# A change to a kernel

A Trainium2 kernel in Tile for eight cores. Each change is traced through the code before it is run; then its result is given, and at the end why.

## The inputs

From the reference program:

~~~python
kernel_name = 'mk_pixart_seq_d1_seqx_r2_87c654'
~~~

The reference program's inputs, by name, type and shape, before any split over the cores:

~~~text
x: bfloat16 [16, 224, 512]
cond_1024: bfloat16 [16, 512]
ctx_1024: bfloat16 [16, 750, 512]
L0_xcond_W_mod: bfloat16 [512, 3072]
L0_xcond_b_mod: bfloat16 [3072]
L0_xcond_W_qkv: bfloat16 [512, 1536]
L0_xcond_b_qkv: bfloat16 [1536]
L0_xcond_W_proj: bfloat16 [512, 512]
L0_xcond_b_proj: bfloat16 [512]
L0_xcond_W_qc: bfloat16 [512, 512]
L0_xcond_b_qc: bfloat16 [512]
L0_xcond_W_kvc: bfloat16 [512, 1024]
L0_xcond_b_kvc: bfloat16 [1024]
L0_xcond_W_cproj: bfloat16 [512, 512]
L0_xcond_b_cproj: bfloat16 [512]
L0_xcond_W_mlp1: bfloat16 [512, 2048]
L0_xcond_b_mlp1: bfloat16 [2048]
L0_xcond_W_mlp2: bfloat16 [2048, 512]
L0_xcond_b_mlp2: bfloat16 [512]
~~~

## The kernel

This version passes the check below.

~~~python
import concourse.bass as bass
import concourse.tile as tile
from concourse import mybir
from concourse.masks import make_identity
from concourse.replica_groups import get_cc_xor_peer_info
BF = mybir.dt.bfloat16
F32 = mybir.dt.float32
AF = mybir.ActivationFunctionType
OP = mybir.AluOpType
PRE = "L0_xcond_"
R8 = ("core_a", "core_b", "hbm")
GROUPS = [list(range(8))]
N = 224
S = 750
KT = 125
HD = 32
SC = HD ** -0.5
def input_shard_spec():
    return {
        "x": (R8, None, None),
        "ctx_1024": (R8, None, None),
        PRE + "W_mod": (None, R8),
        PRE + "b_mod": (R8,),
    }
def kernel(tc, ins, outs):
    nc = tc.nc
    out = outs[0]
    w = {k[len(PRE):]: v for k, v in ins.items() if k.startswith(PRE)}
    x_in, c_in, ctx_in = ins["x"], ins["cond_1024"], ins["ctx_1024"]
    V, A, G, T = nc.vector, nc.scalar, nc.gpsimd, nc.tensor
    ET = mybir.EngineType
    with tc.tile_pool(name="per", bufs=1) as P, \
            tc.tile_pool(name="ov", bufs=1) as OV, \
            tc.tile_pool(name="wk", bufs=2) as K, \
            tc.tile_pool(name="pt", bufs=1) as PTP, \
            tc.psum_pool(name="psS", bufs=2) as psS, \
            tc.psum_pool(name="psO", bufs=1) as psO, \
            tc.psum_pool(name="psD", bufs=3) as psD:
        gated = []
        def load(dst, src, gate=True):
            i = nc.sync.dma_start(out=dst, in_=src)
            if gate:
                gated.append(i)
        c16 = OV.tile([16, 512], BF, name="c16", offset=49152)
        load(c16[:], c_in[:, :], False)
        Wmod = OV.tile([128, 4, 384], BF, name="Wmod", offset=49152 + 1024)
        load(Wmod[:], w["W_mod"][:, :].rearrange("(kc p) n -> p kc n", p=128), False)
        rows = P.tile([35, 128], BF, name="rows")
        r128 = lambda ap: ap.rearrange("(r p) -> r p", p=128)
        A.dma_start(out=rows[32:35, :], in_=r128(w["b_mod"][:]))
        A.dma_start(out=rows[0:4, :], in_=r128(w["b_qkv"][0:512]))
        A.dma_start(out=rows[4:8, :], in_=r128(w["b_qkv"][1024:1536]))
        A.dma_start(out=rows[8:12, :], in_=r128(w["b_qc"][:]))
        A.dma_start(out=rows[12:16, :], in_=r128(w["b_kvc"][512:1024]))
        A.dma_start(out=rows[16:32, :], in_=r128(w["b_mlp1"][:]))
        ctx_sb = [[OV.tile([KT, 3, 512], BF, name=f"ctx{b}{h}", offset=6144 * b + 3072 * h) for h in range(2)] for b in range(2)]
        def load_ctx(b, h, gate):
            load(ctx_sb[b][h][:], ctx_in[b, :, :].rearrange("(p t) d -> p t d", t=6)[:, 3 * h:3 * h + 3, :], gate)
        x_sb = [P.tile([128, 2, 512], BF, name=f"x_sb{b}") for b in range(2)]
        def load_x(b, gate):
            load(x_sb[b][:, 0, :], x_in[b, 0:128, :], gate)
            load(x_sb[b][:, 1, :], x_in[b, 96:224, :], gate)
        def wload(name, c0, c1, offset=None, gate=True):
            kin = w[name].shape[0] // 128
            if offset is None:
                t = P.tile([128, kin, c1 - c0], BF, name=f"w_{name}{c0}")
            else:
                t = OV.tile([128, kin, c1 - c0], BF, name=f"w_{name}{c0}", offset=offset)
            load(t[:], w[name][:, c0:c1].rearrange("(kc p) n -> p kc n", p=128), gate)
            return t
        load_ctx(0, 0, False)
        load_ctx(0, 1, False)
        Wkc = wload("W_kvc", 0, 512, 24576, False)
        load_x(0, False)
        Wqk = wload("W_qkv", 0, 1024, 32768)
        Wv = wload("W_qkv", 1024, 1536, 32768 + 8192)
        Wvc = wload("W_kvc", 512, 1024, 24576 + 4096)
        load_x(1, True)
        Wproj = wload("W_proj", 0, 512)
        brow = P.tile([128, 3, 512], BF, name="brow")
        for i, n in enumerate(("b_proj", "b_cproj", "b_mlp2")):
            load(brow[:, i, :], w[n][:].partition_broadcast(128))
        Wqc = wload("W_qc", 0, 512)
        load_ctx(1, 0, True)
        load_ctx(1, 1, True)
        Wcproj = wload("W_cproj", 0, 512)
        Wm1 = wload("W_mlp1", 0, 2048)
        Wm2 = wload("W_mlp2", 0, 512)
        ident = P.tile([128, 128], BF, name="ident")
        make_identity(nc, ident[:])
        mhalf = P.tile([128, 4], F32, name="mhalf")
        V.memset(mhalf[:], -0.5)
        ones = P.tile([128, 1], BF, name="ones")
        V.memset(ones[:], 1.0)
        rdall = P.tile([128, 16, 8], F32, name="rdall")
        tasks, avail = [], {}
        def add(name, cost, needs, fn, lat=900):
            tasks.append((name, cost, needs, fn, lat))
        clk = {"pe": 0, "act": 0}
        def run_tasks():
            todo = list(tasks)
            tasks.clear()
            while todo:
                best = None
                for i, (name, cost, needs, fn, lat) in enumerate(todo):
                    if any(n not in avail for n in needs):
                        continue
                    t = max([avail[n] for n in needs], default=0)
                    if best is None or t < best[0]:
                        best = (t, i)
                    if t <= clk["pe"]:
                        best = (t, i)
                        break
                assert best is not None, [x[0] for x in todo][:5]
                name, cost, needs, fn, lat = todo.pop(best[1])
                clk["pe"] = max(clk["pe"], best[0]) + cost
                fn()
                avail.setdefault(name, clk["pe"] + lat)
        def rstd_nmr(mv, n, np_):
            ve = K.tile([128, n], F32, name="ve", tag=f"ve{n}", bufs=4)
            rs = K.tile([128, n], F32, name="rs", tag=f"rs{n}", bufs=6)
            nm = K.tile([128, n], F32, name="nm", tag=f"nm{n}", bufs=6)
            V.tensor_scalar(out=ve[:np_], in0=mv[:np_, :, 1], scalar1=1e-6, scalar2=None, op0=OP.add)
            G.tensor_tensor(out=rs[:np_], in0=ve[:np_], in1=mhalf[:np_, :n], op=OP.pow)
            V.scalar_tensor_tensor(out=nm[:np_], in0=mv[:np_, :, 0], scalar=-1.0, in1=rs[:np_], op0=OP.mult, op1=OP.mult)
            return rs, nm
        def stats(src, mv, i, np_):
            st = K.tile([128, 6], F32, name="st", tag="st", bufs=4)
            V.bn_stats(st[:np_], src)
            V.bn_aggr(mv[:np_, i, :], st[:np_])
        def ln_tile(src):
            mv = K.tile([128, 1, 2], F32, name="mv", tag="mv1", bufs=4)
            stats(src, mv, 0, 128)
            rs, nm = rstd_nmr(mv, 1, 128)
            xn = K.tile([128, 512], BF, name="xn", tag="xn", bufs=4)
            V.tensor_scalar(out=xn[:], in0=src, scalar1=rs[:, 0:1], scalar2=nm[:, 0:1], op0=OP.mult, op1=OP.add)
            return xn
        LO = (0, 96)
        WD = (96, 128)
        def transp_tile(xn, t):
            pT = psD.tile([128, 4, 128], BF, name="pT", tag="d")
            for kc in range(4):
                T.transpose(pT[:, kc, 0:WD[t]], xn[:, kc * 128:(kc + 1) * 128], ident[:, 0:WD[t]])
            return pT
        st_ = {}
        def mod_a():
            pt = psD.tile([128, 4, 16], BF, name="pst", tag="d")
            for kc in range(4):
                T.transpose(pt[:, kc, :], c16[:, kc * 128:(kc + 1) * 128], ident[:16, :16])
            th = K.tile([128, 4, 16], F32, name="th", tag="th", bufs=1)
            A.activation(th[:], pt[:], AF.Tanh, scale=0.5)
            sT = P.tile([128, 4, 16], BF, name="sT")
            V.scalar_tensor_tensor(out=sT[:], in0=th[:], scalar=1.0, in1=pt[:], op0=OP.add, op1=OP.mult)
            st_["sT"] = sT
        vecT = P.tile([128, 35], F32, name="vecT")
        bq, bv, bqc, bvc, bm1, bmod = (vecT[:, a:b] for a, b in ((0, 4), (4, 8), (8, 12), (12, 16), (16, 32), (32, 35)))
        mod_src = P.tile([128, 8, 3, 2], F32, name="mod_src")
        modT = P.tile([128, 8, 6], F32, name="modT")
        modS = P.tile([128, 24, 2], F32, name="modS")
        sc1 = P.tile([128, 2, 4, 2], F32, name="sc1")
        def mod_v():
            pv = psD.tile([128, 36], BF, name="psv", tag="d")
            T.transpose(pv[:, 0:35], rows[:], ident[:35, :35])
            V.tensor_copy(vecT[:], pv[:, 0:35])
        def mod_b():
            pm = psD.tile([128, 3, 16], F32, name="psm", tag="d")
            for m in range(3):
                for kc in range(4):
                    T.matmul(pm[:, m, :], lhsT=Wmod[:, kc, m * 128:(m + 1) * 128], rhs=st_["sT"][:, kc, :], start=kc == 0, stop=kc == 3)
            for m in range(3):
                li = V.tensor_scalar(out=mod_src[:, :, m, :], in0=pm[:, m, :].rearrange("p (d b) -> p d b", b=2),
                                     scalar1=0.5, scalar2=bmod[:, m:m + 1], op0=OP.mult, op1=OP.add)
            for g_ in gated:
                tc.add_manual_dep(g_.ins, li.ins.name, mybir.DependencyInfo(mybir.DependencyClass.Sync, mybir.DependencyReason.DATA), reason="the exchange goes first")
            with tc.collective(replica_groups=GROUPS, shared_outs=[modT[:]], sems=1) as cc:
                inc = cc.remote_dma_broadcast_einops(modT[:], mod_src[:].rearrange("p d m b -> p d (m b)"),
                                                     remote_sem=cc.sems[0], rearrange="R P S F -> S P R F")
                cc.wait_inc(cc.sems[0], inc, acquire=[modT[:]])
            V.tensor_copy(modS[:], modT[:].rearrange("p r (m b) -> p (r m) b", b=2))
            V.tensor_scalar(out=sc1[:, 0], in0=modS[:, 4:8, :], scalar1=1.0, scalar2=None, op0=OP.add)
            V.tensor_scalar(out=sc1[:, 1], in0=modS[:, 16:20, :], scalar1=1.0, scalar2=None, op0=OP.add)
        def modulate(pT, dst, b, si, shift0, t):
            for kc in range(4):
                V.tensor_scalar(out=dst[:, kc, LO[t]:LO[t] + WD[t]], in0=pT[:, kc, 0:WD[t]], scalar1=sc1[:, si, kc, b:b + 1],
                                scalar2=modS[:, shift0 + kc, b:b + 1], op0=OP.mult, op1=OP.add)
        x1 = [[P.tile([128, 512], F32, name=f"x1{b}{t}") for t in range(2)] for b in range(2)]
        gate_a = [P.tile([128, 512], BF, name=f"ga{b}") for b in range(2)]
        gate_m = [P.tile([128, 512], BF, name=f"gm{b}") for b in range(2)]
        Wpg = [P.tile([128, 4, 512], BF, name=f"Wpg{b}") for b in range(2)]
        bp = P.tile([128, 2, 512], F32, name="bp")
        def row_bcast(cols, dst):
            rep = K.tile([128, 4, 128], BF, name="rep", tag="rep")
            G.tensor_copy(rep[:], cols.unsqueeze(2).broadcast_to([128, 4, 128]))
            pg = psD.tile([128, 512], F32, name="pg", tag="d")
            for kc in range(4):
                T.matmul(pg[:, kc * 128:(kc + 1) * 128], lhsT=rep[:, kc, :], rhs=ident[:], start=True, stop=True)
            V.tensor_copy(dst, pg[:])
        def vproj(bvcol, W, i):
            rep = K.tile([128, 4, 128], BF, name="rep", tag="rep")
            G.tensor_copy(rep[:], bvcol.unsqueeze(2).broadcast_to([128, 4, 128]))
            pb = psD.tile([128, 512], F32, name="pb", tag="d")
            for kc in range(4):
                T.matmul(pb[:], lhsT=rep[:, kc, :], rhs=W[:, kc, :], start=kc == 0, stop=kc == 3)
            V.tensor_tensor(out=bp[:, i, :], in0=pb[:], in1=brow[:, i, :], op=OP.add)
        def gate_task(b):
            row_bcast(modS[:, 8:12, b], gate_a[b][:])
            for kc in range(4):
                G.tensor_tensor(out=Wpg[b][:, kc, :], in0=Wproj[:, kc, :], in1=gate_a[b][:], op=OP.mult)
        def x1_init(b):
            gb = K.tile([128, 512], F32, name="gb", tag="gb", bufs=1)
            G.tensor_tensor(out=gb[:], in0=gate_a[b][:], in1=bp[:, 0, :], op=OP.mult)
            for t in range(2):
                G.tensor_tensor(out=x1[b][t][:], in0=x_sb[b][:, t, :], in1=gb[:], op=OP.add)
        ctxT = [OV.tile([128, 4, S], BF, name=f"ctxT{b}", offset=12288 + 6016 * b) for b in range(2)]
        kcT = [P.tile([128, 4, S], BF, name=f"kcT{b}") for b in range(2)]
        vc = [P.tile([KT, 6, 16, 33], BF, name=f"vc{b}") for b in range(2)]
        cns = {}
        def ctx_norm(b):
            G.memset(vc[b][:, :, :, 32:33], 1.0)
            for h in range(2):
                mv = K.tile([128, 3, 2], F32, name="mvc", tag="mvc")
                for j in range(3):
                    stats(ctx_sb[b][h][:, j, :], mv, j, KT)
                rs, nm = rstd_nmr(mv, 3, KT)
                for j in range(3):
                    t = h * 3 + j
                    cn = K.tile([128, 512], BF, name="cn", tag="cn", bufs=6)
                    if b == 0 and j == 1:
                        A.activation(cn[:KT], ctx_sb[b][h][:, j, :], AF.Identity, bias=nm[:KT, j:j + 1], scale=rs[:KT, j:j + 1])
                    else:
                        e = V if b == 0 and j == 2 else G
                        e.tensor_scalar(out=cn[:KT], in0=ctx_sb[b][h][:, j, :], scalar1=rs[:KT, j:j + 1], scalar2=nm[:KT, j:j + 1], op0=OP.mult, op1=OP.add)
                    cns[b, t] = cn
        def copy_on(b):
            return A.copy if b == 0 else V.tensor_copy
        def ctx_T(b, t):
            pT = psD.tile([128, 4, 128], BF, name="pcT", tag="d")
            for kc in range(4):
                T.transpose(pT[:, kc, 0:KT], cns[b, t][:KT, kc * 128:(kc + 1) * 128], ident[:KT, :KT])
            copy_on(b if t % 2 else 1)(ctxT[b][:, :, t * KT:(t + 1) * KT], pT[:, :, 0:KT])
        def ctx_k(b, m, hf):
            pk = psD.tile([128, 375], F32, name="pk", tag="d")
            for kc in range(4):
                T.matmul(pk[:], lhsT=Wkc[:, kc, m * 128:(m + 1) * 128], rhs=ctxT[b][:, kc, hf * 375:(hf + 1) * 375], start=kc == 0, stop=kc == 3)
            copy_on(b if m < 2 else 1)(kcT[b][:, m, hf * 375:(hf + 1) * 375], pk[:])
        def ctx_v(b, t):
            pv_ = psD.tile([KT, 512], F32, name="pvv", tag="d")
            for kc in range(4):
                T.matmul(pv_[:], lhsT=ctxT[b][:, kc, t * KT:(t + 1) * KT], rhs=Wvc[:, kc, :], start=kc == 0, stop=kc == 3)
            V.tensor_copy(vc[b][:, t, :, 0:32], pv_[:].rearrange("p (h d) -> p h d", d=32))
        hT = [OV.tile([128, 4, N], BF, name=f"hT{b}", offset=45056 + 1792 * b) for b in range(2)]
        qT = [P.tile([128, 4, N], BF, name=f"qT{b}") for b in range(2)]
        kT = [P.tile([128, 4, N], BF, name=f"kT{b}") for b in range(2)]
        v1 = [P.tile([112, 2, 16, 33], BF, name=f"v1{b}") for b in range(2)]
        xns = {}
        def x_norm(b):
            G.memset(v1[b][:, :, :, 32:33], 1.0)
            for t in range(2):
                xns[b, t] = ln_tile(x_sb[b][:, t, :])
        def x_T(b, t):
            modulate(transp_tile(xns[b, t], t), hT[b], b, 0, 0, t)
        def proj_T(dst, W, col0, src, bias, mp):
            pq = psD.tile([128, 2, N], F32, name="pq", tag="d")
            for j in range(2):
                c0 = col0 + (mp * 2 + j) * 128
                for kc in range(4):
                    T.matmul(pq[:, j, :], lhsT=W[:, kc, c0:c0 + 128], rhs=src[:, kc, :], start=kc == 0, stop=kc == 3)
            if bias is None:
                V.tensor_copy(dst[:, mp * 2:mp * 2 + 2, :], pq[:])
            else:
                V.tensor_tensor(out=dst[:, mp * 2:mp * 2 + 2, :], in0=pq[:],
                                in1=bias[:, mp * 2:mp * 2 + 2].unsqueeze(2).broadcast_to([128, 2, N]), op=OP.add)
        def self_v(b, t):
            pv_ = psD.tile([112, 512], F32, name="pv1", tag="d")
            for kc in range(4):
                T.matmul(pv_[:], lhsT=hT[b][:, kc, t * 112:(t + 1) * 112], rhs=Wv[:, kc, :], start=kc == 0, stop=kc == 3)
            V.tensor_copy(v1[b][:, t, :, 0:32], pv_[:].rearrange("p (h d) -> p h d", d=32))
        qcT = [P.tile([128, 4, N], BF, name=f"qcT{b}") for b in range(2)]
        operands = {("s", b): (qT[b], kT[b], v1[b], 112, 2) for b in range(2)}
        operands.update({("c", b): (qcT[b], kcT[b], vc[b], KT, 6) for b in range(2)})
        ats, pos = {}, {}
        def normalise(po, at, g, rd):
            V.reciprocal(rd.rearrange("p (t h) -> p t h", h=4), po[:, :, :, 32])
            V.tensor_tensor(out=at[:, :, g * 128:(g + 1) * 128].rearrange("p t (h d) -> p t h d", d=32), in0=po[:, :, :, 0:32],
                            in1=rd.rearrange("p (t h) -> p t h", h=4).unsqueeze(3).broadcast_to([128, 2, 4, 32]), op=OP.mult)
        def at_tile(kind, b):
            ats[kind, b] = K.tile([128, 2, 512], BF, name="at", tag="at")
            return ats[kind, b]
        def scores(kind, b, g, r):
            q, k, vv, kt, nkt = operands[kind, b]
            sp = [psS.tile([128, 2, 512], F32, name="sp", tag="sp") for _ in range(2)]
            for c in range(2):
                for h in range(4):
                    T.matmul(sp[h // 2][:kt, h % 2, c * N:(c + 1) * N],
                             lhsT=k[h * 32:(h + 1) * 32, g, (2 * r + c) * kt:(2 * r + c + 1) * kt],
                             rhs=q[h * 32:(h + 1) * 32, g, :], start=True, stop=True)
            pts = []
            for hp in range(2):
                PT = PTP.tile([128, 2, 2 * N], BF, name="PT", tag="PT", bufs=5)
                A.activation(PT[:kt], sp[hp][:kt, :, 0:2 * N], AF.Exp, scale=SC)
                pts.append(PT)
            return pts
        def values(kind, b, g, r, pts):
            q, k, vv, kt, nkt = operands[kind, b]
            if r == 0:
                pos[0] = psO.tile([128, 2, 4, 33], F32, name="po", tag="po")
                if g == 0:
                    at_tile(kind, b)
            po = pos[0]
            first = r == 0
            for h in range(4):
                for c in range(2):
                    for t in range(2):
                        T.matmul(po[:, t, h, :], lhsT=pts[h // 2][:kt, h % 2, c * N + t * 96:c * N + t * 96 + 128],
                                 rhs=vv[:, 2 * r + c, g * 4 + h, :], start=first,
                                 stop=(r == nkt // 2 - 1 and c == 1), skip_group_check=True)
                        first = False
            if r == nkt // 2 - 1:
                normalise(po, ats[kind, b], g, rdall[:, (4 if kind == "c" else 0) + b * 8 + g, :])
                avail[f"at{kind}{b}{g}"] = clk["pe"] + 1300
        def add_attention(kind, b, after):
            rounds = operands[kind, b][4] // 2
            hold = {}
            n = rounds * 4
            for i in range(n + 1):
                g, r = divmod(i, rounds)
                needs = list(after) if i == 0 else []
                if i < n:
                    needs += [f"q{kind}{b}{g // 2}"] + ([f"ks{b}{g // 2}"] if kind == "s" else [f"kc{b}{g}", f"kc{b}{g}a"])
                if i:
                    needs += [f"E{kind}{b}{i - 1}"]
                    rp = (i - 1) % rounds
                    needs += [f"v{kind}{b}{2 * rp}", f"v{kind}{b}{2 * rp + 1}"]
                def fn(i=i, g=g, r=r):
                    pts = None
                    if i < n:
                        pts = scores(kind, b, g, r)
                        clk["act"] = max(clk["act"], clk["pe"] - 400) + 1650
                        avail[f"E{kind}{b}{i}"] = clk["act"] + 150
                    if i:
                        gp, rp = divmod(i - 1, rounds)
                        values(kind, b, gp, rp, hold.pop(i - 1))
                    hold[i] = pts
                add(f"A{kind}{b}{i}", 450 * (i < n) + 400 * (i > 0), needs, fn, 0)
            return [f"A{kind}{b}{n}"]
        aTs, qns = {}, {}
        def at_T(kind, b, g):
            if g == 0:
                aTs[kind, b] = K.tile([128, 4, N], BF, name="aT", tag="aT")
            pT = psD.tile([128, N], BF, name="paT", tag="d")
            at = ats[kind, b]
            for t in range(2):
                T.transpose(pT[:, LO[t]:LO[t] + WD[t]], at[:, t, g * 128:(g + 1) * 128], ident[:, 0:WD[t]])
            V.tensor_copy(aTs[kind, b][:, g, :], pT[:])
        def out_proj(aT, W, dst, t):
            pp = psD.tile([128, 512], F32, name="pp", tag="d")
            for kc in range(4):
                T.matmul(pp[:], lhsT=aT[:, kc, t * 96:t * 96 + 128], rhs=W[:, kc, :], start=kc == 0, stop=kc == 3)
            V.tensor_tensor(out=dst[:], in0=pp[:], in1=dst[:], op=OP.add)
        def mid_proj(b, t):
            out_proj(aTs["s", b], Wpg[b], x1[b][t], t)
            xns["m", b, t] = ln_tile(x1[b][t][:])
            G.tensor_tensor(out=x1[b][t][:], in0=x1[b][t][:], in1=bp[:, 1, :], op=OP.add)
        def mid_T(b, t):
            if t == 0:
                qns[b] = K.tile([128, 4, N], BF, name="qn", tag="qn")
            pT = transp_tile(xns["m", b, t], t)
            V.tensor_copy(qns[b][:, :, LO[t]:LO[t] + WD[t]], pT[:, :, 0:WD[t]])
        h2T = [OV.tile([128, 4, N], BF, name=f"h2T{b}", offset=1792 * b) for b in range(2)]
        hid = [OV.tile([128, 16, N], BF, name=f"hid{b}", offset=32768 + 7168 * b) for b in range(2)]
        gbm = [P.tile([128, 512], F32, name=f"gbm{b}") for b in range(2)]
        def gatem_task(b):
            row_bcast(modS[:, 20:24, b], gate_m[b][:])
            G.tensor_tensor(out=gbm[b][:], in0=gate_m[b][:], in1=brow[:, 2, :], op=OP.mult)
        def post_proj(b, t):
            out_proj(aTs["c", b], Wcproj, x1[b][t], t)
            xns["p", b, t] = ln_tile(x1[b][t][:])
            G.tensor_tensor(out=x1[b][t][:], in0=x1[b][t][:], in1=gbm[b][:], op=OP.add)
        def post_T(b, t):
            modulate(transp_tile(xns["p", b, t], t), h2T[b], b, 1, 12, t)
        phs = {}
        def mlp1(b, mp):
            if mp % 2 == 0:
                phs[0] = psS.tile([128, 2, 512], F32, name="ph", tag="sp")
            for j in range(2):
                m = mp * 2 + j
                ph = phs[0][:, mp % 2, j * N:(j + 1) * N]
                for kc in range(4):
                    T.matmul(ph, lhsT=Wm1[:, kc, m * 128:(m + 1) * 128], rhs=h2T[b][:, kc, :], start=kc == 0, stop=kc == 3)
                A.activation(hid[b][:, m, :], ph, AF.Gelu_apprx_tanh, bias=bm1[:, m:m + 1])
        ys = [[OV.tile([128, 512], BF, name=f"ys{b}{t}", offset=49152 + 2048 * b + 1024 * t) for t in range(2)] for b in range(2)]
        def mlp2(b, t):
            py = psD.tile([128, 512], F32, name="py", tag="d")
            for kc in range(16):
                T.matmul(py[:], lhsT=hid[b][:, kc, t * 96:t * 96 + 128], rhs=Wm2[:, kc, :], start=kc == 0, stop=kc == 15)
            yt = OV.tile([128, 512], F32, name=f"yt{b}{t}", offset=47104)
            V.tensor_tensor(out=yt[:], in0=py[:], in1=gate_m[b][:], op=OP.mult)
            V.tensor_tensor(out=ys[b][t][:], in0=yt[:], in1=x1[b][t][:], op=OP.add)
        ext = dict(L_c=2300, L_rows=2500, L_mod=3800, L_wkc=7200, mod=12000, L_wqk=13500, L_wv=15000, L_wvc=16500, L_x1=17500, L_wp=19000,
                   L_br=20000, L_wqc=21500, L_ctx1=24000, L_wcp=25500, L_wm=35000)
        avail.update(ext)
        for t in range(6):
            avail[f"cn0{t}"] = 6500 + 700 * t
        avail["xn0"] = 11500
        def add_mid(b):
            for g in range(4):
                add(f"aTs{b}{g}", 140, [f"ats{b}{g}"], lambda g=g: at_T("s", b, g), 400)
            for t in range(2):
                add(f"mp{b}{t}", 1050, [f"aTs{b}{g}" for g in range(4)] + [f"wpg{b}", f"x1i{b}", "bp1"], lambda t=t: mid_proj(b, t), 3200)
            for t in range(2):
                add(f"mT{b}{t}", 270, [f"mp{b}{t}"], lambda t=t: mid_T(b, t), 500)
            for mp in range(2):
                add(f"qc{b}{mp}", 920, [f"mT{b}0", f"mT{b}1", "L_wqc"], lambda mp=mp: proj_T(qcT[b], Wqc, 0, qns[b], bqc, mp))
        def add_post(b):
            for g in range(4):
                add(f"aTc{b}{g}", 140, [f"atc{b}{g}"], lambda g=g: at_T("c", b, g), 400)
            for t in range(2):
                add(f"pp{b}{t}", 1050, [f"aTc{b}{g}" for g in range(4)] + [f"gm{b}", "L_wcp"], lambda t=t: post_proj(b, t), 3200)
            for t in range(2):
                add(f"pT{b}{t}", 270, [f"pp{b}{t}"], lambda t=t: post_T(b, t), 900)
        def add_qkv(b):
            for t in range(2):
                add(f"xT{b}{t}", 270, ["xn0" if b == 0 else "x_norm1", "mod"], lambda t=t: x_T(b, t), 900)
            h = [f"xT{b}0", f"xT{b}1"]
            for mp in range(2):
                add(f"qs{b}{mp}", 920, h + ["L_wqk"], lambda mp=mp: proj_T(qT[b], Wqk, 0, hT[b], bq, mp))
                add(f"ks{b}{mp}", 920, h + ["L_wqk"], lambda mp=mp: proj_T(kT[b], Wqk, 512, hT[b], None, mp))
                if mp == 0:
                    for t in range(2):
                        add(f"vs{b}{t}", 1050, h + ["L_wv"], lambda t=t: self_v(b, t))
        def add_ctx_T(b):
            for t in range(6):
                add(f"cT{b}{t}", 270, [f"cn0{t}" if b == 0 else "ctx_norm1"], lambda t=t: ctx_T(b, t), 600)
        def add_k(b, ms):
            for m in ms:
                for hf in range(2):
                    add(f"kc{b}{m}" if hf else f"kc{b}{m}a", 770, [f"cT{b}{t}" for t in range(3 * hf, 3 * hf + 3)] + ["L_wkc"],
                        lambda m=m, hf=hf: ctx_k(b, m, hf))
        def add_v(b):
            for t in range(6):
                add(f"vc{b}{t}", 1050, [f"cT{b}{t}", "L_wvc"], lambda t=t: ctx_v(b, t))
        with tc.manual_schedule(engines={ET.PE, ET.Activation}):
            add("mod_a", 200, ["L_c"], mod_a, 600)
            add("mod_v", 60, ["L_rows"], mod_v, 300)
            add("mod_b", 700, ["mod_a", "mod_v", "L_mod"], mod_b, 300)
            run_tasks()
            ctx_norm(0)
            x_norm(0)
            after = []
            for kind, b in (("s", 0), ("s", 1), ("c", 0), ("c", 1)):
                after = add_attention(kind, b, after)
            for kind, b in (("s", 0), ("s", 1), ("c", 0), ("c", 1)):
                (add_mid if kind == "s" else add_post)(b)
            add_ctx_T(0)
            add_qkv(0)
            add_k(0, range(1))
            add("x_norm1", 0, ["L_x1", "qs00"], lambda: x_norm(1), 2500)
            add("bp0", 1050, ["L_wp", "L_br"], lambda: vproj(bv, Wproj, 0), 800)
            add("wpg0", 300, ["mod", "L_wp"], lambda: gate_task(0), 5500)
            add("x1i0", 0, ["bp0", "wpg0"], lambda: x1_init(0), 3500)
            add_v(0)
            add_k(0, range(1, 4))
            add_qkv(1)
            add("bp1", 1050, ["L_wcp", "L_br"], lambda: vproj(bvc, Wcproj, 1), 800)
            add("wpg1", 300, ["mod", "L_wp"], lambda: gate_task(1), 5500)
            add("x1i1", 0, ["bp0", "wpg1"], lambda: x1_init(1), 3500)
            add("ctx_norm1", 0, ["L_ctx1"], lambda: ctx_norm(1), 4000)
            add("gm0", 300, ["mod", "L_br"], lambda: gatem_task(0), 1500)
            add("gm1", 300, ["mod", "L_br"], lambda: gatem_task(1), 1500)
            add_ctx_T(1)
            add_k(1, range(1))
            add_v(1)
            add_k(1, range(1, 4))
            for b in range(2):
                for mp in range(8):
                    add(f"m1{b}{mp}", 920, [f"pT{b}0", f"pT{b}1", "L_wm", "Ac112"], lambda b=b, mp=mp: mlp1(b, mp))
            run_tasks()
            every = OV.tile([128, 4, 8, 512], BF, name="every", offset=0)
            for b in range(2):
                for t in range(2):
                    mlp2(b, t)
        oview = out[:, :, :].rearrange("(r b) n d -> b n r d", b=2)
        with tc.collective(replica_groups=GROUPS, shared_outs=[every[:]], sems=4) as cc:
            for arm in tc.SwitchCoreId([ET.Pool, ET.SP]):
                r = arm.logical % 8
                if r:
                    p = get_cc_xor_peer_info(arm.logical, r, node_id_4=arm.node_id_4)
                    for i in range(4):
                        lo = 32 * (i % 2)
                        cc.remote_dma(every[lo:, i, r, :], ys[i // 2][i % 2][lo:, :], remote_sem=cc.sems[i], pid=p.peer_pid,
                                      routing_id=p.peer_routing_id, dma_engine_mask=p.peer_dma_mask)
                else:
                    cc.wait_entry_barrier(synchronizes=[every[:]])
                    n = 0
                    for s in range(1, 8):
                        p = get_cc_xor_peer_info(arm.logical + s, s, node_id_4=arm.node_id_4)
                        n += bin(p.peer_dma_mask).count("1")
                    for i in range(4):
                        b, t = divmod(i, 2)
                        lo = 32 * t
                        rows_ = slice(0, 128) if t == 0 else slice(128, 224)
                        nc.sync.dma_start(out=oview[b, rows_, 0], in_=ys[b][t][lo:, :])
                        cc.wait_inc(cc.sems[i], n, acquire=[every[:, i]])
                        nc.sync.dma_start(out=oview[b, rows_, 1:8], in_=every[lo:, i, 1:8, :])
~~~

## The check

Each version is built for the chip and then run in the instruction-level simulator with its race detector on. The run must end, and the outputs must be finite and agree with the reference within bounds. A version can fail by a data race, a semaphore race, a deadlock, NaN or inf, wrong values, a read of memory that it has not written, or a refusal by the build. The simulator fills memory that was never written with NaN and refuses most reads of bytes that still belong to an earlier tile. Tile gives a tile its slot at its first write; tiles of one tag take their slots in the order in which the code first writes them, while other ready work may be reordered; a deadlock over slots is found when the kernel is built.

## Change 1, to the kernel above

~~~diff
--- before.py
+++ after.py
@@ -45,9 +45,10 @@
         load(c16[:], c_in[:, :], False)
         Wmod = OV.tile([128, 4, 384], BF, name="Wmod", offset=49152 + 1024)
         load(Wmod[:], w["W_mod"][:, :].rearrange("(kc p) n -> p kc n", p=128), False)
-        rows = P.tile([35, 128], BF, name="rows")
+        rows = P.tile([32, 128], BF, name="rows")
+        rmod = P.tile([3, 128], BF, name="rmod")
         r128 = lambda ap: ap.rearrange("(r p) -> r p", p=128)
-        A.dma_start(out=rows[32:35, :], in_=r128(w["b_mod"][:]))
+        A.dma_start(out=rmod[:], in_=r128(w["b_mod"][:]))
         A.dma_start(out=rows[0:4, :], in_=r128(w["b_qkv"][0:512]))
         A.dma_start(out=rows[4:8, :], in_=r128(w["b_qkv"][1024:1536]))
         A.dma_start(out=rows[8:12, :], in_=r128(w["b_qc"][:]))
@@ -69,9 +70,9 @@
             load(t[:], w[name][:, c0:c1].rearrange("(kc p) n -> p kc n", p=128), gate)
             return t
         load_ctx(0, 0, False)
+        load_x(0, False)
+        Wkc = wload("W_kvc", 0, 512, 24576, False)
         load_ctx(0, 1, False)
-        Wkc = wload("W_kvc", 0, 512, 24576, False)
-        load_x(0, False)
         Wqk = wload("W_qkv", 0, 1024, 32768)
         Wv = wload("W_qkv", 1024, 1536, 32768 + 8192)
         Wvc = wload("W_kvc", 512, 1024, 24576 + 4096)
@@ -116,12 +117,17 @@
                 clk["pe"] = max(clk["pe"], best[0]) + cost
                 fn()
                 avail.setdefault(name, clk["pe"] + lat)
-        def rstd_nmr(mv, n, np_):
+        def rstd_nmr(mv, n, np_, part=0, made=None):
+            if part == 2:
+                V.scalar_tensor_tensor(out=made[1][:np_], in0=mv[:np_, :, 0], scalar=-1.0, in1=made[0][:np_], op0=OP.mult, op1=OP.mult)
+                return made
             ve = K.tile([128, n], F32, name="ve", tag=f"ve{n}", bufs=4)
             rs = K.tile([128, n], F32, name="rs", tag=f"rs{n}", bufs=6)
             nm = K.tile([128, n], F32, name="nm", tag=f"nm{n}", bufs=6)
             V.tensor_scalar(out=ve[:np_], in0=mv[:np_, :, 1], scalar1=1e-6, scalar2=None, op0=OP.add)
             G.tensor_tensor(out=rs[:np_], in0=ve[:np_], in1=mhalf[:np_, :n], op=OP.pow)
+            if part == 1:
+                return rs, nm
             V.scalar_tensor_tensor(out=nm[:np_], in0=mv[:np_, :, 0], scalar=-1.0, in1=rs[:np_], op0=OP.mult, op1=OP.mult)
             return rs, nm
         def stats(src, mv, i, np_):
@@ -152,30 +158,34 @@
             sT = P.tile([128, 4, 16], BF, name="sT")
             V.scalar_tensor_tensor(out=sT[:], in0=th[:], scalar=1.0, in1=pt[:], op0=OP.add, op1=OP.mult)
             st_["sT"] = sT
-        vecT = P.tile([128, 35], F32, name="vecT")
-        bq, bv, bqc, bvc, bm1, bmod = (vecT[:, a:b] for a, b in ((0, 4), (4, 8), (8, 12), (12, 16), (16, 32), (32, 35)))
+        vecT = P.tile([128, 32], F32, name="vecT")
+        bq, bv, bqc, bvc, bm1 = (vecT[:, a:b] for a, b in ((0, 4), (4, 8), (8, 12), (12, 16), (16, 32)))
         mod_src = P.tile([128, 8, 3, 2], F32, name="mod_src")
         modT = P.tile([128, 8, 6], F32, name="modT")
         modS = P.tile([128, 24, 2], F32, name="modS")
         sc1 = P.tile([128, 2, 4, 2], F32, name="sc1")
         def mod_v():
-            pv = psD.tile([128, 36], BF, name="psv", tag="d")
-            T.transpose(pv[:, 0:35], rows[:], ident[:35, :35])
-            V.tensor_copy(vecT[:], pv[:, 0:35])
+            pv = psD.tile([128, 32], BF, name="psv", tag="d")
+            T.transpose(pv[:], rows[:], ident[:32, :32])
+            V.tensor_copy(vecT[:], pv[:])
         def mod_b():
             pm = psD.tile([128, 3, 16], F32, name="psm", tag="d")
+            pb = psD.tile([128, 4], BF, name="psb", tag="d")
+            T.transpose(pb[:, 0:3], rmod[:], ident[:3, :3])
+            bmod = K.tile([128, 3], F32, name="bmod", tag="bmod", bufs=1)
+            V.tensor_copy(bmod[:], pb[:, 0:3])
             for m in range(3):
                 for kc in range(4):
                     T.matmul(pm[:, m, :], lhsT=Wmod[:, kc, m * 128:(m + 1) * 128], rhs=st_["sT"][:, kc, :], start=kc == 0, stop=kc == 3)
-            for m in range(3):
-                li = V.tensor_scalar(out=mod_src[:, :, m, :], in0=pm[:, m, :].rearrange("p (d b) -> p d b", b=2),
-                                     scalar1=0.5, scalar2=bmod[:, m:m + 1], op0=OP.mult, op1=OP.add)
+            li = V.scalar_tensor_tensor(out=mod_src[:], in0=pm[:].rearrange("p m (d b) -> p d m b", b=2), scalar=0.5,
+                                        in1=bmod[:].unsqueeze(1).unsqueeze(3).broadcast_to([128, 8, 3, 2]), op0=OP.mult, op1=OP.add)
             for g_ in gated:
                 tc.add_manual_dep(g_.ins, li.ins.name, mybir.DependencyInfo(mybir.DependencyClass.Sync, mybir.DependencyReason.DATA), reason="the exchange goes first")
             with tc.collective(replica_groups=GROUPS, shared_outs=[modT[:]], sems=1) as cc:
                 inc = cc.remote_dma_broadcast_einops(modT[:], mod_src[:].rearrange("p d m b -> p d (m b)"),
                                                      remote_sem=cc.sems[0], rearrange="R P S F -> S P R F")
                 cc.wait_inc(cc.sems[0], inc, acquire=[modT[:]])
+        def mod_c():
             V.tensor_copy(modS[:], modT[:].rearrange("p r (m b) -> p (r m) b", b=2))
             V.tensor_scalar(out=sc1[:, 0], in0=modS[:, 4:8, :], scalar1=1.0, scalar2=None, op0=OP.add)
             V.tensor_scalar(out=sc1[:, 1], in0=modS[:, 16:20, :], scalar1=1.0, scalar2=None, op0=OP.add)
@@ -203,9 +213,7 @@
                 T.matmul(pb[:], lhsT=rep[:, kc, :], rhs=W[:, kc, :], start=kc == 0, stop=kc == 3)
             V.tensor_tensor(out=bp[:, i, :], in0=pb[:], in1=brow[:, i, :], op=OP.add)
         def gate_task(b):
-            row_bcast(modS[:, 8:12, b], gate_a[b][:])
-            for kc in range(4):
-                G.tensor_tensor(out=Wpg[b][:, kc, :], in0=Wproj[:, kc, :], in1=gate_a[b][:], op=OP.mult)
+            V.tensor_tensor(out=Wpg[b][:], in0=Wproj[:], in1=gate_a[b][:].unsqueeze(1).broadcast_to([128, 4, 512]), op=OP.mult)
         def x1_init(b):
             gb = K.tile([128, 512], F32, name="gb", tag="gb", bufs=1)
             G.tensor_tensor(out=gb[:], in0=gate_a[b][:], in1=bp[:, 0, :], op=OP.mult)
@@ -215,22 +223,25 @@
         kcT = [P.tile([128, 4, S], BF, name=f"kcT{b}") for b in range(2)]
         vc = [P.tile([KT, 6, 16, 33], BF, name=f"vc{b}") for b in range(2)]
         cns = {}
+        def ctx_stats(b, h):
+            mv = K.tile([128, 3, 2], F32, name="mvc", tag="mvc", bufs=4)
+            for j in range(3):
+                stats(ctx_sb[b][h][:, j, :], mv, j, KT)
+            return mv
+        def ctx_apply(b, h, rn):
+            rs, nm = rn
+            for j in range(3):
+                t = h * 3 + j
+                cn = K.tile([128, 512], BF, name="cn", tag="cn", bufs=6)
+                if b == 0 and j == 1:
+                    A.activation(cn[:KT], ctx_sb[b][h][:, j, :], AF.Identity, bias=nm[:KT, j:j + 1], scale=rs[:KT, j:j + 1])
+                else:
+                    e = V if j == (0 if b == 0 else 2) else G
+                    e.tensor_scalar(out=cn[:KT], in0=ctx_sb[b][h][:, j, :], scalar1=rs[:KT, j:j + 1], scalar2=nm[:KT, j:j + 1], op0=OP.mult, op1=OP.add)
+                cns[b, t] = cn
         def ctx_norm(b):
-            G.memset(vc[b][:, :, :, 32:33], 1.0)
             for h in range(2):
-                mv = K.tile([128, 3, 2], F32, name="mvc", tag="mvc")
-                for j in range(3):
-                    stats(ctx_sb[b][h][:, j, :], mv, j, KT)
-                rs, nm = rstd_nmr(mv, 3, KT)
-                for j in range(3):
-                    t = h * 3 + j
-                    cn = K.tile([128, 512], BF, name="cn", tag="cn", bufs=6)
-                    if b == 0 and j == 1:
-                        A.activation(cn[:KT], ctx_sb[b][h][:, j, :], AF.Identity, bias=nm[:KT, j:j + 1], scale=rs[:KT, j:j + 1])
-                    else:
-                        e = V if b == 0 and j == 2 else G
-                        e.tensor_scalar(out=cn[:KT], in0=ctx_sb[b][h][:, j, :], scalar1=rs[:KT, j:j + 1], scalar2=nm[:KT, j:j + 1], op0=OP.mult, op1=OP.add)
-                    cns[b, t] = cn
+                ctx_apply(b, h, rstd_nmr(ctx_stats(b, h), 3, KT))
         def copy_on(b):
             return A.copy if b == 0 else V.tensor_copy
         def ctx_T(b, t):
@@ -254,7 +265,6 @@
         v1 = [P.tile([112, 2, 16, 33], BF, name=f"v1{b}") for b in range(2)]
         xns = {}
         def x_norm(b):
-            G.memset(v1[b][:, :, :, 32:33], 1.0)
             for t in range(2):
                 xns[b, t] = ln_tile(x_sb[b][:, t, :])
         def x_T(b, t):
@@ -387,6 +397,9 @@
                 ph = phs[0][:, mp % 2, j * N:(j + 1) * N]
                 for kc in range(4):
                     T.matmul(ph, lhsT=Wm1[:, kc, m * 128:(m + 1) * 128], rhs=h2T[b][:, kc, :], start=kc == 0, stop=kc == 3)
+            for j in range(2):
+                m = mp * 2 + j
+                ph = phs[0][:, mp % 2, j * N:(j + 1) * N]
                 A.activation(hid[b][:, m, :], ph, AF.Gelu_apprx_tanh, bias=bm1[:, m:m + 1])
         ys = [[OV.tile([128, 512], BF, name=f"ys{b}{t}", offset=49152 + 2048 * b + 1024 * t) for t in range(2)] for b in range(2)]
         def mlp2(b, t):
@@ -396,12 +409,10 @@
             yt = OV.tile([128, 512], F32, name=f"yt{b}{t}", offset=47104)
             V.tensor_tensor(out=yt[:], in0=py[:], in1=gate_m[b][:], op=OP.mult)
             V.tensor_tensor(out=ys[b][t][:], in0=yt[:], in1=x1[b][t][:], op=OP.add)
-        ext = dict(L_c=2300, L_rows=2500, L_mod=3800, L_wkc=7200, mod=12000, L_wqk=13500, L_wv=15000, L_wvc=16500, L_x1=17500, L_wp=19000,
-                   L_br=20000, L_wqc=21500, L_ctx1=24000, L_wcp=25500, L_wm=35000)
-        avail.update(ext)
+        avail.update(mod=10500, L_wkc=7500, L_wqk=12000, L_wv=13600, L_wvc=15200, L_x1=16000, L_wp=17600, L_br=18800, L_wqc=20400,
+                     L_ctx1=22700, L_wcp=24300, L_wm=37000, xn0=10000)
         for t in range(6):
-            avail[f"cn0{t}"] = 6500 + 700 * t
-        avail["xn0"] = 11500
+            avail[f"cn0{t}"] = 8700 if t < 3 else 12000
         def add_mid(b):
             for g in range(4):
                 add(f"aTs{b}{g}", 140, [f"ats{b}{g}"], lambda g=g: at_T("s", b, g), 400)
@@ -431,46 +442,68 @@
         def add_ctx_T(b):
             for t in range(6):
                 add(f"cT{b}{t}", 270, [f"cn0{t}" if b == 0 else "ctx_norm1"], lambda t=t: ctx_T(b, t), 600)
-        def add_k(b, ms):
+        def add_k(b, ms, hfs):
             for m in ms:
-                for hf in range(2):
+                for hf in hfs:
                     add(f"kc{b}{m}" if hf else f"kc{b}{m}a", 770, [f"cT{b}{t}" for t in range(3 * hf, 3 * hf + 3)] + ["L_wkc"],
                         lambda m=m, hf=hf: ctx_k(b, m, hf))
         def add_v(b):
             for t in range(6):
                 add(f"vc{b}{t}", 1050, [f"cT{b}{t}", "L_wvc"], lambda t=t: ctx_v(b, t))
+        with tc.manual_schedule(engines={ET.PE, ET.Activation, ET.DVE, ET.Pool}):
+            mod_a()
+            mod_b()
+            mvc = ctx_stats(0, 0)
+            for b in range(2):
+                G.memset(v1[b][:, :, :, 32:33], 1.0)
+                G.memset(vc[b][:, :, :, 32:33], 1.0)
+            rnc = rstd_nmr(mvc, 3, KT, 1)
+            mvx = K.tile([128, 2, 2], F32, name="mvx", tag="mvx", bufs=1)
+            stats(x_sb[0][:, 0, :], mvx, 0, 128)
+            rstd_nmr(mvc, 3, KT, 2, rnc)
+            ctx_apply(0, 0, rnc)
+            stats(x_sb[0][:, 1, :], mvx, 1, 128)
+            rnx = rstd_nmr(mvx, 2, 128)
+            for t in range(2):
+                xn = K.tile([128, 512], BF, name="xn", tag="xn", bufs=4)
+                V.tensor_scalar(out=xn[:], in0=x_sb[0][:, t, :], scalar1=rnx[0][:, t:t + 1], scalar2=rnx[1][:, t:t + 1], op0=OP.mult, op1=OP.add)
+                xns[0, t] = xn
+            clk["pe"] = 8700
         with tc.manual_schedule(engines={ET.PE, ET.Activation}):
-            add("mod_a", 200, ["L_c"], mod_a, 600)
-            add("mod_v", 60, ["L_rows"], mod_v, 300)
-            add("mod_b", 700, ["mod_a", "mod_v", "L_mod"], mod_b, 300)
-            run_tasks()
-            ctx_norm(0)
-            x_norm(0)
+            mvc1 = ctx_stats(0, 1)
+            ctx_apply(0, 1, rstd_nmr(mvc1, 3, KT))
+            mod_c()
             after = []
             for kind, b in (("s", 0), ("s", 1), ("c", 0), ("c", 1)):
                 after = add_attention(kind, b, after)
             for kind, b in (("s", 0), ("s", 1), ("c", 0), ("c", 1)):
                 (add_mid if kind == "s" else add_post)(b)
-            add_ctx_T(0)
+            for t in range(3):
+                add(f"cT0{t}", 270, [f"cn0{t}"], lambda t=t: ctx_T(0, t), 600)
+            add("vec", 60, [], mod_v, 300)
             add_qkv(0)
-            add_k(0, range(1))
+            add_k(0, range(4), (0,))
+            for t in range(3, 6):
+                add(f"cT0{t}", 270, [f"cn0{t}"], lambda t=t: ctx_T(0, t), 600)
+            for b in range(2):
+                add(f"ga{b}", 300, ["mod"], lambda b=b: row_bcast(modS[:, 8:12, b], gate_a[b][:]), 800)
+                add(f"wpg{b}", 0, [f"ga{b}", "L_wp"], lambda b=b: gate_task(b), 1500)
             add("x_norm1", 0, ["L_x1", "qs00"], lambda: x_norm(1), 2500)
             add("bp0", 1050, ["L_wp", "L_br"], lambda: vproj(bv, Wproj, 0), 800)
-            add("wpg0", 300, ["mod", "L_wp"], lambda: gate_task(0), 5500)
-            add("x1i0", 0, ["bp0", "wpg0"], lambda: x1_init(0), 3500)
-            add_v(0)
-            add_k(0, range(1, 4))
-            add_qkv(1)
+            add("x1i0", 0, ["bp0", "ga0"], lambda: x1_init(0), 3500)
+            add("ctx_norm1", 0, ["L_ctx1"], lambda: ctx_norm(1), 6500)
             add("bp1", 1050, ["L_wcp", "L_br"], lambda: vproj(bvc, Wcproj, 1), 800)
-            add("wpg1", 300, ["mod", "L_wp"], lambda: gate_task(1), 5500)
-            add("x1i1", 0, ["bp0", "wpg1"], lambda: x1_init(1), 3500)
-            add("ctx_norm1", 0, ["L_ctx1"], lambda: ctx_norm(1), 4000)
+            add("x1i1", 0, ["bp0", "ga1"], lambda: x1_init(1), 3500)
             add("gm0", 300, ["mod", "L_br"], lambda: gatem_task(0), 1500)
             add("gm1", 300, ["mod", "L_br"], lambda: gatem_task(1), 1500)
+            add_k(0, range(1), (1,))
+            add_v(0)
+            add_k(0, range(1, 4), (1,))
+            add_qkv(1)
             add_ctx_T(1)
-            add_k(1, range(1))
+            add_k(1, range(1), (0, 1))
             add_v(1)
-            add_k(1, range(1, 4))
+            add_k(1, range(1, 4), (0, 1))
             for b in range(2):
                 for mp in range(8):
                     add(f"m1{b}{mp}", 920, [f"pT{b}0", f"pT{b}1", "L_wm", "Ac112"], lambda b=b, mp=mp: mlp1(b, mp))
~~~

### Trace

**Step 1. Hunks in order.**
- `rows` shrinks to [32,128]; a new `rmod` [3,128] takes `b_mod`.
- Load order on the sync queue becomes ctx00, x0, Wkc, ctx01; all stay ungated.
- `rstd_nmr` gains `part`/`made`.
- `vecT` goes from 35 to 32 columns. `mod_v` drops to 32. `mod_b` gets `pb` (psD tag "d") and `bmod` (K), and one `scalar_tensor_tensor` replaces three `tensor_scalar`. The tail becomes `mod_c`.
- `gate_task` keeps only a multiply, now on Vector.
- `ctx_norm` is split into `ctx_stats` (mvc bufs 4) and `ctx_apply`; the memsets of `vc`/`v1` move out.
- `mlp1` issues both matmul groups before both Gelus.
- The `avail` table is rewritten, `add_k` takes `hfs`, a first manual block covers PE, ACT, DVE and Pool, and the task list is reordered.

**Step 2. Is every bias row still written under its new name?** `rmod[:]` receives 384/8... the shard of `b_mod` was three rows of 128 before (`rows[32:35]`), so [3,128] fits. `rows` 0:4, 4:8, 8:12, 12:16 and 16:32 cover all 32 rows. `T.transpose(pb[:, 0:3], rmod[:], ident[:3, :3])` gives [128,3]. The Trainium skill's PSUM page says a 2-byte transpose writes slots in pairs and zeroes the partner of an odd last one; that partner is column 3 of `pb`, which is 4 wide and never read.

**Step 3. psD slots in the first block.** Tag "d" has 3 slots. First writes are `pt`, then `pb`, then `pm`, although `pm` is requested before `pb`. A slot comes at first write, so three tiles take three slots and nothing waits. Banks: psS 2×2, psO 1, psD 3, eight in all, unchanged.

**Step 4. The new `scalar_tensor_tensor`.** `pm` is [128,3,16]; as "p d m b" its steps are d 2×8, m 16×3, b 1×2. `in1` has steps 0×8, 1×3, 0×2. The output is [128,8,3,2], contiguous. Value: 0.5·pm + bmod[m], as before. One PSUM tensor input, one SBUF, fp32, all starting at partition 0. Are three free dims on both inputs legal beside an immediate? Earlier uses of this instruction need fewer: `sT` flattens and `nm` is one-dimensional. The skill's page on DVE operands says the layout with three 3-D patterns has no immediate, which speaks of another instruction's layout. It does not give this instruction's limit. This remains open as a possible refusal.

**Step 5. Order in the four-engine block.** DVE: sT, bmod copy, `li`, three ctx stats, `ve`, x stats t0, `nm`, cn0, x stats t1, `ve`, `nm`, xn0, xn1. Pool: whatever the exchange places there, four memsets, pow n=3, cn2, pow n=2. ACT: tanh, cn1. DVE's first `nm` waits for pow, which waits for `ve`, earlier on DVE. cn2 waits for that `nm`. The second `nm` waits for pow n=2, behind cn2 on Pool. No edge runs backwards. Gated loads wait for `li`, and no DVE instruction before `li` reads one: x0 and ctx00 are loaded with `False`. The exchange sends before its `cc.wait_inc`, on every core; where its wait is placed is not printed, but a wait on Pool there would depend on peers' `li`.

**Step 6. `part` 1 and 2.** Part 1 writes `rs` and returns `nm` unwritten; part 2 writes `made[1]` before `ctx_apply(0, 0, rnc)` reads it. `mvx` gets i=0 and i=1 before `rstd_nmr(mvx, 2, 128)`; `mhalf[:, :2]` exists. `xns[0,0]` and `xns[0,1]` are set, replacing `x_norm(0)`. All four ones-columns are memset in this block, ahead of any `values`.

**Step 7. Does `vecT` have a writer before its readers?** `qs00` does not need "vec". The clock starts at 8700. First picks are cT00, cT01, cT02 (each at 8700), then "vec", available at 0, at about 9510. Tasks later in the list are reached only after it; the earlier ones (attention, mid, post) need `qs` results. So `mod_v` precedes every use of `bq`, `bv`, `bqc`, `bvc`, `bm1`.

**Step 8. Names and halves.** hf=0 reads columns 0..374, tiles 0..2; hf=1 reads 375..749, tiles 3..5, and the needs match. For b=0 the calls cover m=0..3 at hf 0, m=0 at hf 1, m=1..3 at hf 1: eight tasks, giving every `kc0m` and `kc0ma`. `ga`, `wpg`, `x1i`, `bp1`, `gm` and the `L_` names all have sources; dropped `L_c`, `L_rows` and `L_mod` have no reader left. `gate_a` is written in `ga` before `gate_task` and `x1_init`. `mod_c` is called before any task reads `modS` or `sc1`.

**Step 9. cn and xn slots.** cn has six: tiles 0..2 come in the first block, 3..5 in `ctx_apply(0, 1, ...)`. `ctx_norm1` needs them back after cT00..cT05, which are listed earlier and available at 8700 and 12000 against 22700. xn has four: x0 two, x1 two, and mid tiles follow `xT`. No cycle.

**Step 10. `mlp1`.** j=0 at columns 0:224 finishes its chain before j=1 starts at 224:448 in the same bank. The second start clears bits, not data, by the PSUM page, and nothing accumulates into j=0 afterwards. Both Gelus wait for PE writes.

**Step 11. SBUF in bytes, 32-byte padding.** Old P: 122,592 (Wm1 and Wm2 16,384 each, kcT 12,032, vc 12,672, the rest 65,120). OV ends at 53,248. K: 27,200. PT: 8,960. Sum 212,000 against 208 KiB = 212,992. Growth: rmod +256, vecT −32, ve2/rs2/nm2 16×32 = +512, mvc +64, mvx +32, bmod +32, in all 864. New sum 212,864, 128 bytes below. It fits, narrowly, on the printed tiles; unlisted constants would matter.

**Step 12. `gate_task`.** [128,4,512] bf16 in SBUF with `gate_a` broadcast at step 0: a legal two-input Vector op, and `Wpg` is complete before `mp`, which needs `wpg{b}`.

**Step 13. Weighing.** Values, slots and orders close. Two build risks stay: the pattern rank in Step 4 and the 128 bytes in Step 11. Neither is shown to fail by a printed line. The riskiest new access is the `vecT` read without a need, closed by `add("vec", 60, [], mod_v, 300)` standing ahead of `add_qkv(0)`. The forecast is a pass, with a build refusal as the alternative.

Verdict before the run: it passes the check (chance of passing: 66 in 100).

### Result

The version was refused by the build.

~~~text
AssertionError: scalar_tensor_tensor: in0 lowers to [[48, 128], [2, 8], [16, 3], [1, 2]], which has 3 free dimensions of more than one element; the compiler back end takes at most two besides the partition dimension (contiguous dimensions merge: slice or rearrange the operand so that they do, or issue one scalar_tensor_tensor per outer index) (the compiler back end: "ScalarTensorTensor instruction requires 2D or 3D inputs")
~~~

## Trying a fix

Step 4 left this open. The message's in0 is `pm` viewed "p d m b": [2, 8], [16, 3], [1, 2], three unmergeable free dimensions where two are allowed; `in1` has three as well. A repair must shorten both; one instruction per `b` does, keeping `bmod`.

~~~diff
--- before.py
+++ after.py
@@ -178,6 +178,7 @@
                 for kc in range(4):
                     T.matmul(pm[:, m, :], lhsT=Wmod[:, kc, m * 128:(m + 1) * 128], rhs=st_["sT"][:, kc, :], start=kc == 0, stop=kc == 3)
-            li = V.scalar_tensor_tensor(out=mod_src[:], in0=pm[:].rearrange("p m (d b) -> p d m b", b=2), scalar=0.5,
-                                        in1=bmod[:].unsqueeze(1).unsqueeze(3).broadcast_to([128, 8, 3, 2]), op0=OP.mult, op1=OP.add)
+            for b in range(2):
+                li = V.scalar_tensor_tensor(out=mod_src[:, :, :, b], in0=pm[:].rearrange("p m (d b) -> p d m b", b=2)[:, :, :, b], scalar=0.5,
+                                            in1=bmod[:].unsqueeze(1).broadcast_to([128, 8, 3]), op0=OP.mult, op1=OP.add)
             for g_ in gated:
                 tc.add_manual_dep(g_.ins, li.ins.name, mybir.DependencyInfo(mybir.DependencyClass.Sync, mybir.DependencyReason.DATA), reason="the exchange goes first")
~~~

Each input now has two free dimensions: [2, 8], [16, 3] for `pm` and [0, 8], [1, 3] for `bmod`. The output's [6, 8], [2, 3] merges into [2, 24]. Both values of `b` together fill `mod_src`, and the gates follow the second write. No tile is added. The 128 bytes of SBUF headroom and the longer four-engine block were never reached by the build and remain the main risk; a pass is still the likelier end. Chance of passing: 70 in 100.

The patched version was refused by the build.

~~~text
ValueError: Not enough space for pool "pt" with 8.75 kb per partition, max_allocated=0 in MemoryType.SB. There was 8.71875 kb per partition left
Pool allocated at kernel.py:35
~~~

### A second try, on top of the first

The first fault is gone: the build now gets past `scalar_tensor_tensor`, and a space fault that it hid shows. Pool "pt" needs 5 × 1,792 = 8,960 bytes, the message's 8.75 kb; 8.71875 kb is 8,928, so 32 bytes are missing. Step 11's total of 212,864 was thus 160 too low, likely from allocations outside the listed tiles. The change's largest growth is `rstd_nmr(mvx, 2, 128)`: its new tags `ve2`, `rs2` and `nm2` get 4 + 6 + 6 slots of 32 bytes, 512 in all, though the only call with n = 2 writes each tag once. A repair must free at least 32 bytes. One slot per n = 2 tag frees 13 × 32 = 416 and makes no tile wait, whereas fewer `mvc` slots could add a wait and leave no margin.

~~~diff
--- before.py
+++ after.py
@@ -122,7 +122,7 @@
                 V.scalar_tensor_tensor(out=made[1][:np_], in0=mv[:np_, :, 0], scalar=-1.0, in1=made[0][:np_], op0=OP.mult, op1=OP.mult)
                 return made
-            ve = K.tile([128, n], F32, name="ve", tag=f"ve{n}", bufs=4)
-            rs = K.tile([128, n], F32, name="rs", tag=f"rs{n}", bufs=6)
-            nm = K.tile([128, n], F32, name="nm", tag=f"nm{n}", bufs=6)
+            ve = K.tile([128, n], F32, name="ve", tag=f"ve{n}", bufs=1 if n == 2 else 4)
+            rs = K.tile([128, n], F32, name="rs", tag=f"rs{n}", bufs=1 if n == 2 else 6)
+            nm = K.tile([128, n], F32, name="nm", tag=f"nm{n}", bufs=1 if n == 2 else 6)
             V.tensor_scalar(out=ve[:np_], in0=mv[:np_, :, 1], scalar1=1e-6, scalar2=None, op0=OP.add)
             G.tensor_tensor(out=rs[:np_], in0=ve[:np_], in1=mhalf[:np_, :n], op=OP.pow)
~~~

The shortage of 32 bytes becomes a surplus of 384. Tags for n = 1 and n = 3 keep their counts, and each n = 2 tag has one tile, so no slot is handed on and no deadlock can come from it. What remains is what the build had not reached: the order of the four-engine block around the exchange, and the simulated values and races. The trace found those closed, so a pass is likely. Chance of passing: 80 in 100.

The patched version passed the check.

The run confirms the patched version in the simulator; it was not run on a chip. Two instructions over `b` cure the first fault and keep half of the fold's saving, two instructions in place of three where the change wanted one; the three n = 2 tags lose only unused slots, with no order added. What holds the other 160 bytes is a guess, marked "likely"; that number also assumes exactly 212,992 usable bytes.

## Why change 1 failed

The rule that decides the first refusal comes from the message: this instruction takes at most two free dimensions of more than one element besides the partition dimension. Two dimensions merge only where the outer step equals the inner step times the inner count. For m over b that product is 2 and m steps 16; for d over m it is 48 and d steps 2. Before the change, one `tensor_scalar` per m protected these lines: `pm[:, m, :]` is contiguous, so its d and b merge, and the bias was a per-partition scalar.

The second refusal follows another rule. A tag takes its `bufs` count times its largest padded tile from the moment its pool is laid out, however few tiles the code writes into it. A name built from n, such as `ve{n}`, therefore reserves a full new set of slots for each new n. The version before the change never called `rstd_nmr` with n = 2.

On a chip. The build refuses this version, so no program exists and nothing reaches a chip.

The trace in hindsight. Step 4 stood at the right line and wrote out the three steps of each input, then left the place "open as a possible refusal", and Step 13 forecast a pass because no printed line showed a failure. The failed merge was in reach from the step's own numbers. Its remark that earlier uses need fewer dimensions also pointed to the risk.

Step 11's "It fits, narrowly" is refuted by the second run. Its recount of the printed tiles and its growth of 864 bytes are right, but the usable size is given only as about 208 KiB, so the margin of 128 bytes was not assured. The step itself said that unlisted constants would matter. It also counted the 16 slots of the n = 2 tags without asking whether one call needs them; the patched version shows that three are enough.

Step 2's "384/8" is false: the shard of `b_mod` itself holds 384 values, three rows of 128, as `rows[32:35]` shows.

To carry over. When a loop of `tensor_scalar` calls is folded into one `scalar_tensor_tensor`, write each input's [step, count] list after merging and refuse more than two free dimensions of more than one element, broadcast dimensions included. When a helper builds tags from an argument, count the slots that each new value reserves, and treat a margin of a few slots as no margin.
